# A change to a kernel

A Trainium2 kernel in raw Bass. Each change is traced through the code before it is run; then its result is given, and at the end why.

## The inputs

From the reference program:

~~~python
kernel_name = 'mk_cond_resid_d2_seqx_r4_0cd306'
~~~

The reference program's inputs, by name, type and shape:

~~~text
x: float32 [128, 64, 512]
itok_B_0_7: int32 [128]
fside_8xS_0: float32 [8, 64]
itok_B_0_6: int32 [128]
L0_cond_weights: float32 [8, 64, 64]
L1_cond_W: float32 [512, 512]
L1_cond_A: float32 [8, 16, 512]
L1_cond_Bm: float32 [8, 512, 16]
L1_cond_scalings: float32 [8]
~~~

## The kernel

This version passes the check below.

~~~python
from contextlib import ExitStack
import concourse.bass as bass
from concourse import mybir
F32 = mybir.dt.float32
F32R = mybir.dt.float32r
BF16 = mybir.dt.bfloat16
I32 = mybir.dt.int32
ALU = mybir.AluOpType
ACT = mybir.ActivationFunctionType
AX_X = mybir.AxisListType.X
ds = bass.ds
def cond_residual_layers(nc, x, subject, bias, adapter, w, W, A, Bm, scal, out):
    B, C, T = x.shape
    S = w.shape[0]
    K, R, _ = A.shape
    P = 128
    TC = T // P
    G = 4
    GR = G * R
    assert 2 * C == P and T % P == 0 and T * 4 == 2048 and GR <= 64 and K == S == 8
    PAIRS = B // 2
    MIXED = K // 2
    XR = 4
    OR = 4
    AHEAD = 3
    W_BATCH, W_AHEAD, W_SUBJECT, W_PLACE = 0, 2, 4, 6
    HEAD = 4
    BODY = 8
    BODIES = 6
    TAIL = HEAD + BODY * BODIES
    assert PAIRS == 64 and BODIES == K - 2 and TAIL % 4 == 0 and TAIL <= PAIRS - MIXED
    with ExitStack() as ctx:
        def sb(name, shape, dt=F32):
            return ctx.enter_context(nc.sbuf_tensor(name, shape, dt))
        def sem(name):
            return ctx.enter_context(nc.semaphore(name))
        m_hi = sb("m_hi", [P, K * TC * T], F32R)
        m_lo = sb("m_lo", [P, K * TC * T], F32R)
        wt = sb("wt", [P, TC, T])
        b_parts = sb("b_parts", [P, T], F32R)
        a_f = sb("a_f", [GR, T])
        a_parts = sb("a_parts", [P, T], F32R)
        b_nat = sb("b_nat", [P, K, TC * R])
        b_dup = sb("b_dup", [P, TC, P // R, R])
        x_ring = sb("x_ring", [P, XR, T])
        o_ring = sb("o_ring", [P, OR, T])
        w_nat = o_ring
        p_all = sb("p_all", [P, S, C])
        bias_all = sb("bias_all", [P, S, C])
        p_pair = sb("p_pair", [P, XR, P])
        bias_pair = sb("bias_pair", [P, XR, P])
        x1 = sb("x1", [P, 2, TC, P])
        x1_hi = sb("x1_hi", [P, 2, TC, P], F32R)
        x1_lo = sb("x1_lo", [P, 2, TC, P], F32R)
        m_f = sb("m_f", [P, 2, T])
        ident = sb("ident", [P, P])
        before = sb("before", [P, P])
        ones = sb("ones", [P, P])
        before_b = sb("before_b", [P, P], BF16)
        ones_b = sb("ones_b", [P, P], BF16)
        ident_b = sb("ident_b", [P, P], BF16)
        ident_halves = sb("ident_halves", [P, C])
        scal_all = sb("scal_all", [P, K])
        neg = sb("neg", [P, 2])
        iota_i = sb("iota_i", [P, B], I32)
        iota = sb("iota", [P, B])
        pid_i = sb("pid_i", [P, 1], I32)
        ids_i = sb("ids_i", [P, 2], I32)
        ids = sb("ids", [P, 2])
        vals = sb("vals", [P, 3], BF16)
        onehot = sb("onehot", [P, K], BF16)
        cnt_i = sb("cnt_i", [P, 2, K], I32)
        even_odd = sb("even_odd", [P, 2, K])
        key = sb("key", [P, K])
        prec = sb("prec", [P, K, K])
        prec_n = sb("prec_n", [P, 2, K, K])
        at_place = sb("at_place", [P, K, K])
        start = sb("start", [P, 2, K])
        last = sb("last", [P, K])
        quant = sb("quant", [P, 3, K])
        quant_b = sb("quant_b", [P, 3])
        small = sb("small", [P, 2])
        place = sb("place", [P, B], BF16)
        table = sb("table", [1, PAIRS * 8], I32)
        order = sb("order", [1, K], I32)
        order_f = sb("order_f", [1, K])
        ps = ctx.enter_context(nc.psum_tensor("ps", [P, 8, 512], F32))
        b_turned_at = ps[:, 6, :].rearrange("p (c n) -> p n c", c=TC)
        ids_in = sem("ids_in")
        subject_in = sem("subject_in")
        w_in = sem("w_in")
        w0_in = sem("w0_in")
        bias_in = sem("bias_in")
        bnat_in = sem("bnat_in")
        scal_in = sem("scal_in")
        consts = sem("consts")
        consts_b = sem("consts_b")
        p_ready = sem("p_ready")
        dve_step = sem("dve_step")
        oh_ready = sem("oh_ready")
        counted = sem("counted")
        place_ready = sem("place_ready")
        batches_tabled = sem("batches_tabled")
        others_tabled = sem("others_tabled")
        order_ready = sem("order_ready")
        batches_ready = sem("batches_ready")
        others_ready = sem("others_ready")
        wt_turned = sem("wt_turned")
        wt_copied = sem("wt_copied")
        b_nat_ready = sem("b_nat_ready")
        b_dupped = sem("b_dupped")
        b_turned = sem("b_turned")
        b_rounded = sem("b_rounded")
        b_ready = sem("b_ready")
        warmed = sem("warmed")
        a_in = sem("a_in")
        a_rounded = sem("a_rounded")
        a_ready = sem("a_ready")
        m_summed = sem("m_summed")
        m_added = sem("m_added")
        m_hi_ready = sem("m_hi_ready")
        m_ready = sem("m_ready")
        x_in = [sem(f"x_in{i}") for i in range(XR)]
        pair_ready = sem("pair_ready")
        l0_done = sem("l0_done")
        x1_ready = sem("x1_ready")
        x1_hi_ready = sem("x1_hi_ready")
        x1_lo_ready = sem("x1_lo_ready")
        l1_done = sem("l1_done")
        l1_even_done = sem("l1_even_done")
        out_ready = sem("out_ready")
        out_odd_ready = sem("out_odd_ready")
        even_out = [sem(f"even_out{i}") for i in range(OR)]
        odd_out = [sem(f"odd_out{i}") for i in range(OR)]
        def at_least(eng, s, v):
            if not isinstance(v, int) or v > 0:
                eng.wait_ge(s, v)
        def pairs(eng, step, head=HEAD):
            for j in range(head):
                step(j, j, None)
            with eng.Fori(0, BODIES) as n:
                for u in range(BODY):
                    step(n * BODY + (head + u), (head + u) % 8, n)
            for j in range(head + BODY * BODIES, PAIRS):
                step(j, j % 8, None)
        def tiles_of(j, u, n):
            if n is not None:
                return {5: [(n + 2, 0)], 7: [(n + 2, 1)], 1: [(n + 2, 2)], 3: [(n + 2, 3)]}.get(u, [])
            return {1: [(1, 0)], 2: [(1, 1)], 3: [(1, 2), (1, 3)]}.get(j, [])
        def split_at(j, u, n):
            if n is not None:
                return {4: [(n + 1, 3)], 6: [(n + 2, 0)], 0: [(n + 2, 1)], 2: [(n + 2, 2)]}.get(u, [])
            return {2: [(1, 0)], 3: [(1, 1)], TAIL: [(K - 1, 3)]}.get(j, [])
        def makes_parts(j, u, n):
            if n is None:
                return 1 if j == 1 else None
            return n + 2 if u == HEAD else None
        def n_of_mixed(j):
            return j - (PAIRS - MIXED) if isinstance(j, int) and j >= PAIRS - MIXED else None
        def words(eng, regs, where, most):
            eng.load(regs, where)
            return [eng.snap(r, min_val=0, max_val=most) for r in regs]
        def after(j, u, each):
            return j * (each // XR) + (each - each // XR * (u % XR))
        block = ctx.enter_context(nc.Block())
        @block.sync
        def _(sp):
            with nc.allow_non_contiguous_dma(reason="indices, one per partition"):
                sp.dma_start(ids_i[:, 0:1], adapter.rearrange("(b a) -> b a", a=1)).then_inc(ids_in, 16)
            sp.dma_start(b_nat[:], Bm.rearrange("k (p c) r -> p k (c r)", c=TC)).then_inc(bnat_in, 16)
            for half in range(2):
                sp.dma_start(p_all[C * half:C * half + C], w.rearrange("s c d -> c s d")).then_inc(w0_in, 16)
            sp.dma_start(w_nat[:], W.rearrange("(c p) t -> p c t", p=P)).then_inc(w_in, 16)
            sp.dma_start(bias_all[:], bias.rearrange("s d -> (s d)").rearrange("(a n) -> a n", a=1)
                         .to_broadcast([P, S * C]).rearrange("p (s d) -> p s d", s=S)).then_inc(bias_in, 16)
            regs = [sp.alloc_register(f"sp_word{i}") for i in range(4)]
            def load_a(i):
                k, = words(sp, regs[:1], order[0:1, ds(i, 1)], K - 1)
                at_least(sp, a_ready, i)
                sp.dma_start(a_f[:], A[ds(k, 1)].to_broadcast([G, R, T])).then_inc(a_in, 16)
            def load_x(j, slot, b):
                at_least(sp, l0_done, j - XR + 1)
                for half in range(2):
                    sp.dma_start(x_ring[C * half:C * half + C, slot, :], x[ds(b[half], 1)]
                                 .rearrange("b c t -> (b c) t")).then_inc(x_in[slot], 16)
            sp.wait_ge(order_ready, 1)
            load_a(0)
            sp.wait_ge(batches_ready, 1)
            for j in range(AHEAD):
                load_x(j, j, words(sp, regs[:2], table[0:1, j * 8:j * 8 + 2], B - 1))
            load_a(1)
            def step(j, u, n):
                more = not isinstance(j, int) or j + AHEAD < PAIRS
                b = words(sp, regs[:4 if more else 1], table[0:1, ds(j * 8, 4 if more else 1)], B - 1)
                if more:
                    load_x(j + AHEAD, (u + AHEAD) % XR, b[W_AHEAD:W_AHEAD + 2])
                if n is not None and u == HEAD - 1:
                    load_a(n + 2)
                sp.wait_ge(out_ready, j + 1)
                sp.dma_start(out[ds(b[0], 1)].rearrange("b c t -> (b c) t"),
                             o_ring[0:C, u % OR, :]).then_inc(even_out[u % OR], 16)
            pairs(sp, step, HEAD - 1)
            for slot in range(OR):
                sp.wait_ge(even_out[slot], 16 * (PAIRS // OR))
                sp.wait_ge(odd_out[slot], 16 * (PAIRS // OR))
        @block.gpsimd
        def _(pool):
            nc.gpsimd.iota(iota_i[:], [[1, B]], base=0, channel_multiplier=0).then_inc(consts, 1)
            nc.gpsimd.iota(pid_i[:], [[0, 1]], base=0, channel_multiplier=1).then_inc(consts, 1)
            nc.gpsimd.memset(ones[:], 1.0).then_inc(consts, 1)
            nc.gpsimd.memset(ident[:], 0.0).then_inc(consts, 1)
            nc.gpsimd.memset(p_pair[:], 0.0).then_inc(consts, 1)
            pool.wait_ge(consts, 5)
            nc.gpsimd.affine_select(out=before[:], in_=ones[:], compare_op=ALU.is_gt, fill=0.0, base=0,
                                    pattern=[[1, P]], channel_multiplier=-1).then_inc(consts, 1)
            nc.gpsimd.affine_select(out=ident[:], in_=ident[:], compare_op=ALU.not_equal, fill=1.0, base=0,
                                    pattern=[[-1, P]], channel_multiplier=1).then_inc(consts, 1)
            nc.gpsimd.memset(neg[:], 0.0).then_inc(consts, 1)
            pool.wait_ge(consts, 8)
            nc.gpsimd.affine_select(out=neg[:, 0:1], in_=neg[:, 0:1], compare_op=ALU.is_gt, fill=-1.0,
                                    base=2 * R, pattern=[[0, 1]], channel_multiplier=-1).then_inc(consts, 1)
            nc.gpsimd.affine_select(out=neg[:, 1:2], in_=neg[:, 1:2], compare_op=ALU.is_gt, fill=-1.0,
                                    base=R, pattern=[[0, 1]], channel_multiplier=-1).then_inc(consts, 1)
            pool.wait_ge(consts, 10)
            nc.gpsimd.affine_select(out=neg[:, 1:2], in_=neg[:, 1:2], compare_op=ALU.is_gt, fill=0.0,
                                    base=2 * R, pattern=[[0, 1]], channel_multiplier=-1).then_inc(consts, 1)
            pool.wait_ge(consts, 11)
            nc.gpsimd.affine_select(out=neg[:, 1:2], in_=neg[:, 1:2], compare_op=ALU.is_gt, fill=-1.0,
                                    base=3 * R, pattern=[[0, 1]], channel_multiplier=-1).then_inc(consts, 1)
            nc.gpsimd.memset(b_dup[:], 0.0).then_inc(consts, 1)
            pool.wait_ge(consts, 13)
            nc.gpsimd.memset(a_parts[GR:P, :].bitcast(F32), 0.0).then_inc(consts, 1)
            pool.wait_ge(consts, 14)
            pool.wait_ge(bnat_in, 16)
            pool.wait_ge(scal_in, 16)
            nc.gpsimd.tensor_tensor(b_nat[:], b_nat[:], scal_all[:].unsqueeze(2).to_broadcast([P, K, TC * R]),
                                    ALU.mult).then_inc(b_nat_ready, 1)
            pool.wait_ge(b_nat_ready, 1)
            regs = [pool.alloc_register(f"pool_word{i}") for i in range(2)]
            def dup_b(i):
                k, = words(pool, regs[:1], order[0:1, ds(i, 1)], K - 1)
                at_least(pool, b_turned, i)
                nc.gpsimd.tensor_copy(b_dup[:, :, 0:G, :], b_nat[:, ds(k, 1), :].rearrange("p k (c r) -> p (k c) r", c=TC)
                                      .unsqueeze(2).to_broadcast([P, TC, G, R])).then_inc(b_dupped, 1)
            pool.wait_ge(order_ready, 1)
            dup_b(0)
            pool.wait_ge(w0_in, 32)
            pool.wait_ge(consts_b, 4)
            nc.gpsimd.tensor_tensor(p_all[:], p_all[:], ident_halves[:].unsqueeze(1).to_broadcast([P, S, C]),
                                    ALU.add).then_inc(p_ready, 1)
            pool.wait_ge(b_dupped, 1)
            pool.wait_ge(p_ready, 1)
            pool.wait_ge(bias_in, 16)
            pool.wait_ge(others_ready, 2)
            def step(j, u, n):
                place_at = n + 2 if n is not None and u == HEAD else 1 if n is None and j == 1 else None
                if place_at is not None:
                    dup_b(place_at)
                    pool.wait_ge(b_dupped, place_at + 1)
                slot = u % XR
                at_least(pool, x1_ready, j - XR + 1)
                s = words(pool, regs, table[0:1, ds(j * 8 + W_SUBJECT, 2)], S - 1)
                def place_p(half):
                    rows = slice(C * half, C * half + C)
                    nc.gpsimd.tensor_copy(p_pair[rows, slot, rows], p_all[rows, ds(s[half], 1), :]
                                          .rearrange("p s d -> p (s d)")).then_inc(pair_ready, 1)
                at_least(pool, pair_ready, j * 4)
                place_p(1)
                pool.wait_ge(pair_ready, j * 4 + 1)
                place_p(0)
                for half in range(2):
                    nc.gpsimd.tensor_copy(bias_pair[:, slot, C * half:C * half + C], bias_all[:, ds(s[half], 1), :]
                                          .rearrange("p s d -> p (s d)")).then_inc(pair_ready, 1)
            pairs(pool, step)
        @block.vector
        def _(dve):
            steps = [0]
            def did(ins):
                steps[0] += 1
                ins.then_inc(dve_step, 1)
                return steps[0]
            def need(number):
                dve.wait_ge(dve_step, number)
            def tt(o, a, b, op):
                return did(nc.vector.tensor_tensor(o, a, b, op))
            counts, earlier = ps[:, 0, 0:K], ps[:, 0, K:2 * K]
            over_k = [P, K, K]
            dve.wait_ge(consts, 2)
            iota_done = did(nc.vector.tensor_copy(iota[:], iota_i[:]))
            dve.wait_ge(consts, 7)
            nc.vector.tensor_copy(ones_b[:], ones[:]).then_inc(consts_b, 1)
            nc.vector.tensor_copy(before_b[:], before[:]).then_inc(consts_b, 1)
            nc.vector.tensor_copy(ident_b[:], ident[:]).then_inc(consts_b, 1)
            nc.vector.tensor_tensor(ident_halves[:], ident[:, 0:C], ident[:, C:2 * C], ALU.add).then_inc(consts_b, 1)
            dve.wait_ge(ids_in, 16)
            need(did(nc.vector.tensor_copy(ids[:, 0:1], ids_i[:, 0:1])))
            nc.vector.tensor_scalar(onehot[:], iota[:, 0:K], ids[:, 0:1], None, ALU.is_equal).then_inc(oh_ready, 1)
            dve.wait_ge(counted, 1)
            key_done = did(nc.vector.scalar_tensor_tensor(out=key[:], in0=counts, scalar=float(K), in1=iota[:, 0:K],
                                                          op0=ALU.mult, op1=ALU.subtract))
            cnt_done = did(nc.vector.tensor_copy(cnt_i[:, 0], counts))
            need(key_done)
            prec_done = tt(prec[:], key[:].unsqueeze(1).to_broadcast(over_k), key[:].unsqueeze(2).to_broadcast(over_k),
                           ALU.is_gt)
            need(cnt_done)
            odd_done = did(nc.vector.tensor_scalar(cnt_i[:, 1], cnt_i[:, 0], 1, None, ALU.bitwise_and))
            need(prec_done)
            place_of_done = did(nc.vector.tensor_reduce(quant[:, 1, :], prec[:], AX_X, ALU.add))
            need(odd_done)
            did(nc.vector.tensor_copy(even_odd[:, 1], cnt_i[:, 1]))
            even_done = tt(even_odd[:, 0], counts, cnt_i[:, 1], ALU.subtract)
            need(place_of_done)
            at_done = tt(at_place[:], quant[:, 1, :].unsqueeze(1).to_broadcast(over_k),
                         iota[:, 0:K].unsqueeze(2).to_broadcast(over_k), ALU.is_equal)
            need(even_done)
            prec_n_done = [tt(prec_n[:, h], prec[:], even_odd[:, h].unsqueeze(1).to_broadcast(over_k), ALU.mult)
                           for h in range(2)][-1]
            need(at_done)
            at_done = tt(at_place[:], at_place[:], iota[:, 0:K].unsqueeze(1).to_broadcast(over_k), ALU.mult)
            need(prec_n_done)
            start_done = did(nc.vector.tensor_reduce(start[:].rearrange("p h k -> p (h k)"),
                                                     prec_n[:].rearrange("p h k m -> p (h k) m"), AX_X, ALU.add))
            need(at_done)
            order_done = did(nc.vector.tensor_reduce(order_f[:], at_place[0:1], AX_X, ALU.add))
            need(start_done)
            tt(quant[:, 0, :], start[:, 0], earlier, ALU.add)
            left_done = tt(start[:, 1], start[:, 1], start[:, 0], ALU.subtract)
            need(order_done)
            nc.vector.tensor_copy(order[:], order_f[:]).then_inc(order_ready, 1)
            whole_done = did(nc.vector.tensor_reduce(small[:, 0:1], even_odd[:, 0], AX_X, ALU.add))
            last_done = tt(last[:], even_odd[:, 0], earlier, ALU.is_equal)
            did(nc.vector.tensor_copy(vals[:, 0:1], pid_i[:]))
            need(whole_done)
            need(did(nc.vector.scalar_tensor_tensor(out=start[:, 1], in0=start[:, 1], scalar=small[:, 0:1],
                                                    in1=even_odd[:, 0], op0=ALU.add, op1=ALU.subtract)))
            need(tt(quant[:, 2, :], last[:], start[:, 1], ALU.mult))
            need(tt(quant[:], quant[:], onehot[:].unsqueeze(1).to_broadcast([P, 3, K]), ALU.mult))
            dve.wait_ge(subject_in, 16)
            did(nc.vector.tensor_copy(vals[:, 1:2], ids_i[:, 1:2]))
            need(did(nc.vector.tensor_reduce(quant_b[:], quant[:], AX_X, ALU.add)))
            did(nc.vector.tensor_copy(vals[:, 2:3], quant_b[:, 1:2]))
            nc.vector.tensor_scalar(place[:], iota[:], quant_b[:, 2:3], quant_b[:, 0:1],
                                    ALU.subtract, ALU.is_equal).then_inc(place_ready, 1)
            dve.wait_ge(batches_tabled, 1)
            rows_of = table[:].rearrange("a (j e) -> a j e", e=8)
            batches = ps[0:1, 1, 0:B].rearrange("a (j h) -> a j h", h=2)
            did(nc.vector.tensor_copy(rows_of[:, :, W_BATCH:W_BATCH + 2], batches))
            need(did(nc.vector.tensor_copy(rows_of[:, 0:PAIRS - AHEAD, W_AHEAD:W_AHEAD + 2], batches[:, AHEAD:, :])))
            nc.vector.memset(small[:, 1:2], 0.0).then_inc(batches_ready, 1)
            def a_split(i):
                dve.wait_ge(a_rounded, i + 1)
                nc.vector.scalar_tensor_tensor(out=a_parts[0:GR, :], in0=a_parts[0:GR, :], scalar=neg[0:GR, 0:1], in1=a_f[:],
                                               op0=ALU.mult, op1=ALU.add).then_inc(a_ready, 1)
            def b_split(i):
                dve.wait_ge(b_rounded, i + 1)
                nc.vector.scalar_tensor_tensor(out=b_parts[:], in0=b_parts[:], scalar=neg[:, 1:2], in1=b_turned_at,
                                               op0=ALU.mult, op1=ALU.add).then_inc(b_ready, 1)
            def m_add(t, chunk):
                dve.wait_ge(m_summed, t + 1)
                at_least(dve, m_ready, t - 1)
                nc.vector.tensor_tensor(m_f[:, chunk % 2], ps[:, 4 + chunk % 2, :], wt[:, chunk, :],
                                        ALU.add).then_inc(m_added, 1)
            def m_split(t, chunk):
                dve.wait_ge(m_hi_ready, t + 1)
                cols = ds(t * T, T) if not isinstance(t, int) else slice(t * T, t * T + T)
                nc.vector.tensor_tensor(m_lo[:, cols], m_f[:, chunk % 2], m_hi[:, cols], ALU.subtract).then_inc(m_ready, 1)
            def x1_add(j, u):
                dve.wait_ge(l0_done, j + 1)
                at_least(dve, x1_lo_ready, j - 1)
                nc.vector.tensor_tensor(x1[:, u % 2], ps[:, u % 2, :].rearrange("p (c n) -> p c n", c=TC),
                                        bias_pair[:, u % XR, :].unsqueeze(1).to_broadcast([P, TC, P]),
                                        ALU.add).then_inc(x1_ready, 1)
            def x1_split(j, u):
                dve.wait_ge(x1_hi_ready, j + 1)
                nc.vector.tensor_tensor(x1_lo[:, u % 2], x1[:, u % 2], x1_hi[:, u % 2],
                                        ALU.subtract).then_inc(x1_lo_ready, 1)
            dve.wait_ge(consts, 14)
            b_split(0)
            a_split(0)
            dve.wait_ge(wt_copied, TC)
            m_add(0, 0)
            m_add(1, 1)
            m_split(0, 0)
            x1_add(0, 0)
            m_add(2, 2)
            m_split(1, 1)
            x1_split(0, 0)
            m_add(3, 3)
            m_split(2, 2)
            m_split(3, 3)
            def step(j, u, n):
                if not isinstance(j, int) or j + 1 < PAIRS:
                    x1_add(j + 1, u + 1)
                    x1_split(j + 1, u + 1)
                for place_at, chunk in split_at(j, u, n):
                    m_split(place_at * TC + chunk, chunk)
                if makes_parts(j, u, n) is not None:
                    a_split(makes_parts(j, u, n))
                    b_split(makes_parts(j, u, n))
                for place_at, chunk in tiles_of(j, u, n):
                    m_add(place_at * TC + chunk, chunk)
                if n is None and j == HEAD - 1:
                    m_split(TC + 2, 2)
            pairs(dve, step)
        @block.scalar
        def _(act):
            act.dma_start(scal_all[:], scal.rearrange("(a k) -> a k", a=1).to_broadcast([P, K])).then_inc(scal_in, 16)
            with nc.allow_non_contiguous_dma(reason="indices, one per partition"):
                act.dma_start(ids_i[:, 1:2], subject.rearrange("(b a) -> b a", a=1)).then_inc(subject_in, 16)
            reg = act.alloc_register("act_word")
            act.wait_ge(consts, 3)
            nc.scalar.activation(x1[:, 0, 0, 0:1], ones[:, 0:1], ACT.Copy).then_inc(warmed, 1)
            def a_round(i):
                act.wait_ge(a_in, 16 + i * 16)
                at_least(act, m_summed, i * TC)
                nc.scalar.activation(a_parts[0:GR, :], a_f[:], ACT.Copy).then_inc(a_rounded, 1)
            def b_round(i):
                act.wait_ge(b_turned, i + 1)
                at_least(act, m_summed, i * TC)
                nc.scalar.activation(b_parts[:], b_turned_at, ACT.Copy).then_inc(b_rounded, 1)
            def m_round(t, chunk):
                act.wait_ge(m_added, t + 1)
                cols = ds(t * T, T) if not isinstance(t, int) else slice(t * T, t * T + T)
                nc.scalar.activation(m_hi[:, cols], m_f[:, chunk % 2], ACT.Copy).then_inc(m_hi_ready, 1)
            def x1_round(j, u):
                act.wait_ge(x1_ready, j + 1)
                at_least(act, l1_done, j - 1)
                nc.scalar.activation(x1_hi[:, u % 2], x1[:, u % 2], ACT.Copy).then_inc(x1_hi_ready, 1)
            def copy_out(j, u):
                at_least(act, even_out[u % OR], after(j - OR, u, 16))
                at_least(act, odd_out[u % OR], after(j - OR, u, 16))
                if n_of_mixed(j) is None:
                    act.wait_ge(l1_done, j + 1)
                    nc.scalar.activation(o_ring[:, u % OR, :], ps[:, 2 + u % 2, :], ACT.Copy).then_inc(out_ready, 1)
                else:
                    act.wait_ge(l1_even_done, n_of_mixed(j) + 1)
                    nc.scalar.activation(o_ring[0:C, u % OR, :], ps[0:C, 2 + u % 2, :], ACT.Copy).then_inc(out_ready, 1)
                    act.wait_ge(l1_done, j + 1)
                    nc.scalar.activation(o_ring[C:2 * C, u % OR, :], ps[C:2 * C, 4 + u % 2, :],
                                         ACT.Copy).then_inc(out_odd_ready, 1)
            def store_odd(j, u, b):
                if n_of_mixed(j) is None:
                    act.wait_ge(out_ready, j + 1)
                else:
                    act.wait_ge(out_odd_ready, n_of_mixed(j) + 1)
                act.dma_start(out[ds(b, 1)].rearrange("b c t -> (b c) t"),
                              o_ring[C:2 * C, u % OR, :]).then_inc(odd_out[u % OR], 16)
            def copy_wt(c):
                act.wait_ge(wt_turned, c + 1)
                nc.scalar.activation(wt[:, c, :], ps[:, 2 + c % 2, :], ACT.Copy).then_inc(wt_copied, 1)
            act.wait_ge(others_tabled, 1)
            rows_of = table[:].rearrange("a (j e) -> a j e", e=8)
            nc.scalar.activation(rows_of[:, :, W_SUBJECT:W_SUBJECT + 2], ps[0:1, 7, B:2 * B]
                                 .rearrange("a (j h) -> a j h", h=2), ACT.Copy).then_inc(others_ready, 1)
            nc.scalar.activation(rows_of[:, :, W_PLACE:W_PLACE + 2], ps[0:1, 7, 2 * B:3 * B]
                                 .rearrange("a (j h) -> a j h", h=2), ACT.Copy).then_inc(others_ready, 1)
            b_round(0)
            a_round(0)
            copy_wt(0)
            copy_wt(1)
            copy_wt(2)
            copy_wt(3)
            m_round(0, 0)
            m_round(1, 1)
            act.wait_ge(warmed, 1)
            x1_round(0, 0)
            m_round(2, 2)
            m_round(3, 3)
            act.wait_ge(batches_ready, 1)
            def step(j, u, n):
                if not isinstance(j, int) or j + 1 < PAIRS:
                    x1_round(j + 1, u + 1)
                if makes_parts(j, u, n) is not None:
                    a_round(makes_parts(j, u, n))
                    b_round(makes_parts(j, u, n))
                b, = words(act, [reg], table[0:1, ds(j * 8 + (W_BATCH + 1), 1)], B - 1)
                copy_out(j, u)
                for place_at, chunk in tiles_of(j, u, n):
                    m_round(place_at * TC + chunk, chunk)
                store_odd(j, u, b)
            pairs(act, step)
        @block.tensor
        def _(pe):
            pe.wait_ge(consts_b, 3)
            pe.wait_ge(oh_ready, 1)
            nc.tensor.matmul(ps[:, 0, 0:K], ones_b[:], onehot[:], start=True, stop=True)
            nc.tensor.matmul(ps[:, 0, K:2 * K], before_b[:], onehot[:], start=True, stop=True).then_inc(counted, 1)
            def turn_w(c):
                at_least(pe, wt_copied, c - 1)
                for o in range(TC):
                    nc.tensor.matmul(ps[:, 2 + c % 2, o * P:o * P + P], w_nat[:, o, c * P:c * P + P], ident[:],
                                     is_transpose=True, start=o == 0, stop=False)
                nc.tensor.matmul(ps[:, 2 + c % 2, c * P:c * P + P], ident_b[:], ident_b[:],
                                 start=False, stop=True).then_inc(wt_turned, 1)
            def turn_b(i):
                pe.wait_ge(b_dupped, i + 1)
                at_least(pe, b_ready, i)
                for c in range(TC):
                    mm = nc.tensor.transpose(ps[:, 6, c * P:c * P + P],
                                             b_dup[:, c].rearrange("p g r -> p (g r)"), ident[:])
                mm.then_inc(b_turned, 1)
            pe.wait_ge(place_ready, 1)
            nc.tensor.matmul(ps[0:1, 1, 0:B], vals[:, 0:1], place[:], start=True, stop=True).then_inc(batches_tabled, 1)
            for m in range(1, 3):
                mm = nc.tensor.matmul(ps[0:1, 7, m * B:(m + 1) * B], vals[:, m:m + 1], place[:],
                                      start=True, stop=True)
            mm.then_inc(others_tabled, 1)
            turn_b(0)
            pe.wait_ge(w_in, 16)
            turn_w(0)
            def m_product(t, chunk):
                at_least(pe, m_added, t - 1)
                nc.tensor.matmul(ps[:, 4 + chunk % 2, :], a_parts[:, chunk * P:chunk * P + P], b_parts[:],
                                 start=True, stop=True).then_inc(m_summed, 1)
            def layer0(j, u):
                slot = u % XR
                pe.wait_ge(x_in[slot], after(j, u, 32))
                pe.wait_ge(pair_ready, j * 4 + 4)
                at_least(pe, x1_ready, j - 1)
                for c in range(TC):
                    mm = nc.tensor.matmul(ps[:, u % 2, c * P:c * P + P], x_ring[:, slot, c * P:c * P + P],
                                          p_pair[:, slot, :], start=True, stop=True)
                mm.then_inc(l0_done, 1)
            def layer1(j, u, k, bank, done, tiles_awaited=False):
                pe.wait_ge(x1_lo_ready, j + 1)
                at_least(pe, out_ready, j - 1)
                if n_of_mixed(j) is not None:
                    at_least(pe, out_odd_ready, n_of_mixed(j) - 1)
                for c in range(TC):
                    if tiles_awaited:
                        pe.wait_ge(m_ready, c + 1)
                    for part, m in ((x1_hi, m_hi), (x1_hi, m_lo), (x1_lo, m_hi)):
                        mm = nc.tensor.matmul(ps[:, bank, :], part[:, u % 2, c, :],
                                              m[:, ds(k * (TC * T) + c * T, T)],
                                              start=(c == 0 and part is x1_hi and m is m_hi),
                                              stop=(c == TC - 1 and part is x1_lo))
                mm.then_inc(done, 1)
            turn_w(1)
            turn_w(2)
            pe.wait_ge(a_ready, 1)
            pe.wait_ge(b_ready, 1)
            m_product(0, 0)
            turn_w(3)
            m_product(1, 1)
            layer0(0, 0)
            m_product(2, 2)
            m_product(3, 3)
            pe.wait_ge(others_ready, 2)
            regs = [pe.alloc_register(f"pe_word{i}") for i in range(2)]
            def step(j, u, n):
                mixed = n_of_mixed(j) is not None
                k = words(pe, regs[:2 if mixed else 1], table[0:1, ds(j * 8 + W_PLACE, 2 if mixed else 1)], K - 1)
                if not isinstance(j, int) or j + 1 < PAIRS:
                    layer0(j + 1, u + 1)
                if makes_parts(j, u, n) is not None:
                    turn_b(makes_parts(j, u, n))
                if n is not None and u == HEAD + 1:
                    pe.wait_ge(m_ready, n * TC + 2 * TC)
                if n is None and j == TAIL + 1:
                    pe.wait_ge(m_ready, K * TC)
                layer1(j, u, k[0], 2 + u % 2, l1_even_done if mixed else l1_done, tiles_awaited=n is None and j == 0)
                if mixed:
                    layer1(j, u, k[1], 4 + u % 2, l1_done)
                for place_at, chunk in tiles_of(j, u, n):
                    pe.wait_ge(a_ready, place_at + 1)
                    pe.wait_ge(b_ready, place_at + 1)
                    m_product(place_at * TC + chunk, chunk)
            pairs(pe, step)
_INS = ['x', 'itok_B_0_7', 'fside_8xS_0', 'itok_B_0_6', 'L0_cond_weights', 'L1_cond_W', 'L1_cond_A', 'L1_cond_Bm',
        'L1_cond_scalings']
_OUTS = [((128, 64, 512), 'float32')]
def kernel(**inputs):
    import numpy as _np
    import concourse.bacc as _bacc
    from concourse import mybir as _mybir
    from concourse.bass_utils import run_bass_kernel_spmd as _run
    nc = _bacc.Bacc("TRN2", target_bir_lowering=False, num_devices=1)
    arrays, args = {}, []
    for name in _INS:
        a = _np.ascontiguousarray(inputs[name])
        arrays[f"in_{name}_dram"] = a
        args.append(nc.dram_tensor(f"in_{name}_dram", a.shape, _mybir.dt.from_np(a.dtype), kind="ExternalInput").ap())
    for i, (shape, dtype) in enumerate(_OUTS):
        dt = _mybir.dt.from_np(_np.dtype(dtype))
        args.append(nc.dram_tensor(f"out_{i}_dram", shape, dt, kind="ExternalOutput").ap())
    cond_residual_layers(nc, *args)
    r = _run(nc, [arrays], core_ids=[0])
    return r.results[0]["out_0_dram"]
~~~

## The check

Each version is built for the chip and then run in the instruction-level simulator with its race detector on. The run must end, and the outputs must be finite and agree with the reference within bounds. A version can fail by a data race, a semaphore race, a deadlock, NaN or inf, wrong values, a read of memory that it has not written, or a refusal by the build. The simulator fills memory that was never written with NaN and refuses most reads of bytes that still belong to an earlier tile.

## Change 1, to the kernel above

~~~diff
--- before.py
+++ after.py
@@ -88,7 +88,7 @@
         b_turned_at = ps[:, 6, :].rearrange("p (c n) -> p n c", c=TC)
         ids_in = sem("ids_in")
         subject_in = sem("subject_in")
-        w_in = sem("w_in")
+        w_in = [sem(f"w_in{c}") for c in range(TC)]
         w0_in = sem("w0_in")
         bias_in = sem("bias_in")
         bnat_in = sem("bnat_in")
@@ -170,9 +170,11 @@
             sp.dma_start(b_nat[:], Bm.rearrange("k (p c) r -> p k (c r)", c=TC)).then_inc(bnat_in, 16)
             for half in range(2):
                 sp.dma_start(p_all[C * half:C * half + C], w.rearrange("s c d -> c s d")).then_inc(w0_in, 16)
-            sp.dma_start(w_nat[:], W.rearrange("(c p) t -> p c t", p=P)).then_inc(w_in, 16)
-            sp.dma_start(bias_all[:], bias.rearrange("s d -> (s d)").rearrange("(a n) -> a n", a=1)
-                         .to_broadcast([P, S * C]).rearrange("p (s d) -> p s d", s=S)).then_inc(bias_in, 16)
+            def load_w(c):
+                cols = slice(c * P, c * P + P)
+                sp.dma_start(w_nat[:, :, cols], W[:, cols].rearrange("(o p) t -> p o t", p=P)).then_inc(w_in[c], 16)
+            load_w(0)
+            load_w(1)
             regs = [sp.alloc_register(f"sp_word{i}") for i in range(4)]
             def load_a(i):
                 k, = words(sp, regs[:1], order[0:1, ds(i, 1)], K - 1)
@@ -185,9 +187,14 @@
                                  .rearrange("b c t -> (b c) t")).then_inc(x_in[slot], 16)
             sp.wait_ge(order_ready, 1)
             load_a(0)
+            load_w(2)
             sp.wait_ge(batches_ready, 1)
             for j in range(AHEAD):
                 load_x(j, j, words(sp, regs[:2], table[0:1, j * 8:j * 8 + 2], B - 1))
+                if j == 0:
+                    sp.dma_start(bias_all[:], bias.rearrange("s d -> (s d)").rearrange("(a n) -> a n", a=1)
+                                 .to_broadcast([P, S * C]).rearrange("p (s d) -> p s d", s=S)).then_inc(bias_in, 16)
+                    load_w(3)
             load_a(1)
             def step(j, u, n):
                 more = not isinstance(j, int) or j + AHEAD < PAIRS
@@ -250,7 +257,6 @@
                                     ALU.add).then_inc(p_ready, 1)
             pool.wait_ge(b_dupped, 1)
             pool.wait_ge(p_ready, 1)
-            pool.wait_ge(bias_in, 16)
             pool.wait_ge(others_ready, 2)
             def step(j, u, n):
                 place_at = n + 2 if n is not None and u == HEAD else 1 if n is None and j == 1 else None
@@ -268,6 +274,8 @@
                 place_p(1)
                 pool.wait_ge(pair_ready, j * 4 + 1)
                 place_p(0)
+                if isinstance(j, int) and j == 0:
+                    pool.wait_ge(bias_in, 16)
                 for half in range(2):
                     nc.gpsimd.tensor_copy(bias_pair[:, slot, C * half:C * half + C], bias_all[:, ds(s[half], 1), :]
                                           .rearrange("p s d -> p (s d)")).then_inc(pair_ready, 1)
@@ -357,6 +365,8 @@
                                                op0=ALU.mult, op1=ALU.add).then_inc(b_ready, 1)
             def m_add(t, chunk):
                 dve.wait_ge(m_summed, t + 1)
+                if isinstance(t, int) and t < TC:
+                    dve.wait_ge(wt_copied, t + 1)
                 at_least(dve, m_ready, t - 1)
                 nc.vector.tensor_tensor(m_f[:, chunk % 2], ps[:, 4 + chunk % 2, :], wt[:, chunk, :],
                                         ALU.add).then_inc(m_added, 1)
@@ -377,7 +387,6 @@
             dve.wait_ge(consts, 14)
             b_split(0)
             a_split(0)
-            dve.wait_ge(wt_copied, TC)
             m_add(0, 0)
             m_add(1, 1)
             m_split(0, 0)
@@ -455,13 +464,13 @@
             nc.scalar.activation(rows_of[:, :, W_PLACE:W_PLACE + 2], ps[0:1, 7, 2 * B:3 * B]
                                  .rearrange("a (j h) -> a j h", h=2), ACT.Copy).then_inc(others_ready, 1)
             b_round(0)
+            copy_wt(0)
             a_round(0)
-            copy_wt(0)
             copy_wt(1)
             copy_wt(2)
-            copy_wt(3)
             m_round(0, 0)
             m_round(1, 1)
+            copy_wt(3)
             act.wait_ge(warmed, 1)
             x1_round(0, 0)
             m_round(2, 2)
@@ -486,6 +495,7 @@
             nc.tensor.matmul(ps[:, 0, 0:K], ones_b[:], onehot[:], start=True, stop=True)
             nc.tensor.matmul(ps[:, 0, K:2 * K], before_b[:], onehot[:], start=True, stop=True).then_inc(counted, 1)
             def turn_w(c):
+                pe.wait_ge(w_in[c], 16)
                 at_least(pe, wt_copied, c - 1)
                 for o in range(TC):
                     nc.tensor.matmul(ps[:, 2 + c % 2, o * P:o * P + P], w_nat[:, o, c * P:c * P + P], ident[:],
@@ -506,8 +516,8 @@
                                       start=True, stop=True)
             mm.then_inc(others_tabled, 1)
             turn_b(0)
-            pe.wait_ge(w_in, 16)
             turn_w(0)
+            turn_w(1)
             def m_product(t, chunk):
                 at_least(pe, m_added, t - 1)
                 nc.tensor.matmul(ps[:, 4 + chunk % 2, :], a_parts[:, chunk * P:chunk * P + P], b_parts[:],
@@ -535,14 +545,13 @@
                                               start=(c == 0 and part is x1_hi and m is m_hi),
                                               stop=(c == TC - 1 and part is x1_lo))
                 mm.then_inc(done, 1)
-            turn_w(1)
-            turn_w(2)
             pe.wait_ge(a_ready, 1)
             pe.wait_ge(b_ready, 1)
             m_product(0, 0)
-            turn_w(3)
+            turn_w(2)
             m_product(1, 1)
             layer0(0, 0)
+            turn_w(3)
             m_product(2, 2)
             m_product(3, 3)
             pe.wait_ge(others_ready, 2)
~~~

### Trace

**Step 1. The hunks in order.**
- `w_in` becomes a list of TC = 4 semaphores.
- SP: the one load of `w_nat` (an alias of `o_ring`) becomes `load_w(c)`, a block of 128 columns. Blocks 0 and 1 stay early, and the `bias_all` load leaves its place.
- SP: `load_w(2)` follows `load_a(0)`. The bias load and `load_w(3)` follow `load_x` of j = 0.
- Pool: `wait_ge(bias_in, 16)` moves from before the loop into step j == 0, ahead of the `bias_pair` copies.
- DVE: `m_add` gains `wait_ge(wt_copied, t + 1)` for t < 4, and the single wait for `wt_copied` TC goes.
- ACT: `copy_wt(0)` goes ahead of `a_round(0)`, and `copy_wt(3)` goes after `m_round(1, 1)`.
- PE: `turn_w` waits on `w_in[c]`. New order: turn 0, turn 1, product 0, turn 2, product 1, `layer0(0,0)`, turn 3, products 2 and 3. Banks 2 to 5 and bank 0 are touched.

**Step 2. Shapes of `load_w`.** `W` is 512 by 512. `W[:, cols].rearrange("(o p) t -> p o t", p=P)` gives [128, 4, 128]. `w_nat[:, :, cols]` is [128, OR=4, 128]. The sizes match, the last dimension is contiguous at 512 bytes, and partitions come from dim 0 only. `turn_w(c)` reads `w_nat[:, o, c * P:c * P + P]` for o = 0..3, which is exactly block c. Each block has its own semaphore and reaches 16 only through its own DMA. The Trainium skill's page on DMA says only the full 16 means that all data has landed, and warns against two in-flight DMAs sharing one semaphore; here they do not share. The old name `w_in` as a scalar has no remaining use, since the old PE wait is removed.

**Step 3. Can `o_ring` be overwritten while it still holds W?** The first writer is `copy_out(0)` on ACT, after `l1_done` reaches 1. That increment sits on the last matmul of `layer1(0)`, issued after `turn_w(3)`. The skill's TensorE page says matmuls complete in program order, so all four turns have read by then. Each turn also waited for its load, so the load's write precedes as well. The late `load_w(3)` changes nothing here.

**Step 4. Banks 2 and 3 between PE and ACT.** Turns 0 and 1 go to banks 2 and 3 with no earlier use. Turn 2 into bank 2 waits for `wt_copied` 1, the end of `copy_wt(0)`. Turn 3 into bank 3 waits for 2, the end of `copy_wt(1)`. `copy_wt(c)` waits for `wt_turned` c + 1, carried by the last matmul of the turn.

Next come the `layer1` writes, since the DVE wait for all four copies is gone. `layer1(0)` writes bank 2 after `x1_lo_ready` 1. That comes from `x1_split(0)`, which follows `m_add(2, 2)` on DVE, and `m_add(2, 2)` has waited for `wt_copied` 3. So `copy_wt(2)` has left bank 2. `layer1(1)` writes bank 3 after `x1_lo_ready` 2, from the first loop step on DVE, after `m_add(3, 3)` with `wt_copied` 4. So `copy_wt(3)` has left bank 3. Both are covered by explicit waits.

**Step 5. Reads of `wt`.** `m_add(t, t)` reads `wt[:, t]`. With t = 0, 1, 2, 3 the waits are 1, 2, 3, 4, and ACT's copies increment in order 0..3. For t = 4 to 7, `m_add` comes from `tiles_of` with integer j; `t < TC` is false, but DVE has already passed the wait for 4. In the Fori t is no int, and the same earlier wait holds.

**Step 6. Does the new order form a cycle?** Walk of the prologue:
- SP issues blocks 0 and 1, waits for `order_ready` (DVE, from PE's `counted`), loads A and block 2, then waits for `batches_ready`. That needs PE's `batches_tabled`, issued before `turn_b(0)` and any turn of W.
- PE: `turn_b(0)` needs Pool's `dup_b(0)`, which needs `order_ready`, `bnat_in` and `scal_in`, none from the bias. Turns 0 and 1 need only blocks 0 and 1.
- ACT: `b_round(0)`, then `copy_wt(0)` on `wt_turned` 1. PE reaches turn 0 before it waits for `a_ready`, so `a_round(0)` follows. DVE's `b_split(0)` and `a_split(0)` release PE.
- PE: product 0; turn 2 on `wt_copied` 1 and block 2; product 1. ACT: copies 1 and 2, then `m_round(0)` and `m_round(1)` on `m_added` 1 and 2. DVE gives both: `m_summed` 2, `wt_copied` 2, and `m_ready` at t = 1 needs 0.

**Step 7. The second half of the prologue.** PE's `layer0(0, 0)` needs `x_in[0]` 32 and `pair_ready` 4. Does Pool's moved bias wait feed back? The bias DMA is issued after `load_x(0)`, which needs only `batches_ready`; nothing in that chain waits for Pool's pair step. Then turn 3 needs block 3, issued directly after the bias, and `wt_copied` 2.

DVE: `m_split(0)` on `m_hi_ready` 1, `x1_add(0)` on `l0_done` 1, then `m_add(2)` on `m_summed` 3, `wt_copied` 3 and `m_ready` 1. PE's product 2 needs `m_added` 1 only. ACT: `copy_wt(3)` on `wt_turned` 4, `x1_round(0)` on `x1_ready` 1, `m_round(2)` on `m_added` 3. DVE: `m_split(1)` on `m_hi_ready` 2, `x1_split(0)`, then `m_add(3)` on `m_summed` 4, `wt_copied` 4 and `m_ready` 2. PE's product 3 needs `m_added` 2, already there. The chain runs through to the loop.

SP's `load_a(1)` waits for `a_ready` 1, which `a_split(0)` gives. No cycle remains.

**Step 8. Bias.** `bias_all` is first read by Pool's two copies of step 0, directly behind the moved wait. Step 0 is in the unrolled HEAD, so `isinstance(j, int) and j == 0` is true once, and later steps come after it on Pool. `x1_add(0)` reads `bias_pair` after `l0_done`, which followed `pair_ready` 4, counting both copies.

**Step 9. Other buffers.** Products 0 and 2 share bank 4: product 2 waits for `m_added` 1, so DVE has read it; product 3 waits for 2 on bank 5. `m_f` half 0 is rewritten by `m_add(2)` only after `m_ready` 1. The warming write of `x1[:, 0, 0, 0:1]` is followed on the same in-order ACT queue by `others_ready` and `a_rounded`, through which DVE still passes before `x1_add(0)`. `layer0(0)` on bank 0 follows the `counts` readers: DVE's `batches_ready` precedes `load_x(0)`, and so `x_in[0]`.

**Step 10. Values.** In `turn_w`, the first transpose has `start=o == 0`, which clears the bits of its bank only. Turn 1 directly follows turn 0 but lies in another bank, and the `ident_b` matmul adds to its own bank before any other write there. The products and sums keep their operands.

**Step 11. Weighing.** The riskiest new access is `layer1(0)` writing bank 2 after the removal of the full `wt_copied` wait; `dve.wait_ge(wt_copied, t + 1)` in `m_add(2, 2)`, ahead of `x1_split(0)`, closes it. No fault was met on the page; a pass is expected.

Verdict before the run: it passes the check (chance of passing: 89 in 100).

### Result

The version passed the check.

## Why change 1 passed

A near version deadlocked:

~~~text
DeadlockException: Deadlock detected!
simulate(): machine quiescent with 23 timeline(s) still parked — deadlock:
  The program has branches, so an instruction said to be still to come may never run.
  Core 0: PL is stuck at I-870 (RegisterAlu, just before kernel.py:278): bias_in (Sem107) is 0 and must be >= 16. Nothing found on this core adds to it.
  Core 0: PE is stuck at I-2762 (Matmult, kernel.py:529): pair_ready (Sem141) is 2 and must be >= 4. PL I-868 (TensorCopy, kernel.py:278) would add 1, but comes 1 instruction after I-870, where PL is stuck; 93 more instructions would add to it.
[cut]
~~~

From that version to this one:

~~~diff
--- before.py
+++ after.py
@@ -193,5 +193,7 @@
                 load_x(j, j, words(sp, regs[:2], table[0:1, j * 8:j * 8 + 2], B - 1))
                 if j == 0:
-                            load_w(3)
+                    sp.dma_start(bias_all[:], bias.rearrange("s d -> (s d)").rearrange("(a n) -> a n", a=1)
+                                 .to_broadcast([P, S * C]).rearrange("p (s d) -> p s d", s=S)).then_inc(bias_in, 16)
+                    load_w(3)
             load_a(1)
             def step(j, u, n):
~~~

The easiest place to break is the bias, because its load and its wait both move. Pool now waits with `pool.wait_ge(bias_in, 16)` inside step j == 0, between `place_p(0)` and the two `bias_pair` copies. The only increment of `bias_in` is the `sp.dma_start(bias_all[:], ...)` under `if j == 0:`, issued after `load_x(0)`, which needs `batches_ready` and nothing from the pair steps. So the wait is met once the DMA lands, and the copies read landed bytes.

The near version has only `load_w(3)` under that `if`. Its message says `bias_in` "is 0 and must be >= 16" and "Nothing found on this core adds to it". Pool had done its two `place_p` copies, so `pair_ready` stood at 2. `layer0(0, 0)` waits for 4, so PE stopped too.

The deciding rule comes from the code and the message: a wait needs an issued increment that does not depend on anything the waiter does after that wait.

The dropped `wait_ge(wt_copied, TC)` is replaced by `dve.wait_ge(wt_copied, t + 1)`. In `m_add(2, 2)`, ahead of `x1_split(0, 0)`, it also keeps `layer1(0)` off bank 2 until `copy_wt(2)` is done. Dropping that line was not run.

On a chip. No chip run of this version is shown, and a pass in the simulator leaves that open.

The trace in hindsight. The forecast was right. Steps 7 and 8 decided it: step 7 found that the bias DMA needs only `batches_ready` and that nothing in its chain waits for Pool's pair step, and step 8 found the copies directly behind the wait. Step 4 closed banks 2 and 3 with `wt_copied` 3 and 4. Recounted: `turn_w(2)` waits for 1, `turn_w(3)` for 2, products 2 and 3 for `m_added` 1 and 2, and `pair_ready` 4 is two `place_p` plus two bias copies. The pass settles, for the simulator, that the new prologue order has no cycle and that the column loads into `w_nat` cover what the turns read. No step rested on left-out lines.

To carry over. When a DMA and the wait on it are both moved in raw Bass, find the one line that increments that semaphore, and check that it is still issued and that nothing before it on its queue waits for work that the released engine does only after that wait. When one full wait is split into smaller ones, check which later bank writes it also protected.
